# A change to a kernel

A Trainium2 kernel in Tile for eight cores. Each change is traced through the code before it is run; then its result is given, and at the end why.

## The inputs

From the reference program:

~~~python
kernel_name = 'mk_early_fusion_d1_tok_img256_r4_ac461f'
~~~

The reference program's inputs, by name, type and shape, before any split over the cores:

~~~text
x: bfloat16 [4, 64, 128, 64]
txt: bfloat16 [4, 512, 64]
L0_tok_W: bfloat16 [64, 1152]
L0_attn_ln_gamma: bfloat16 [64]
L0_attn_ln_beta: bfloat16 [64]
L0_attn_Wq: bfloat16 [64, 64]
L0_attn_bq: bfloat16 [64]
L0_attn_Wk: bfloat16 [64, 64]
L0_attn_bk: bfloat16 [64]
L0_attn_Wv: bfloat16 [64, 64]
L0_attn_bv: bfloat16 [64]
L0_attn_Wpos: bfloat16 [64, 64]
L0_attn_u_bias: bfloat16 [4, 16]
L0_attn_v_bias: bfloat16 [4, 16]
L0_attn_Wout: bfloat16 [64, 64]
L0_attn_bout: bfloat16 [64]
L0_ffn_Wq_pk: bfloat16 [64, 512]
L0_ffn_pk_keys: bfloat16 [2, 64, 8, 32]
L0_ffn_Wq: bfloat16 [64, 512]
L0_ffn_keys_table: bfloat16 [32768, 64]
L0_ffn_values_table: bfloat16 [32768, 64]
L0_ffn_Wo: bfloat16 [512, 64]
~~~

## The kernel

This version passes the check below.

~~~python
import numpy as np
import ml_dtypes
import concourse.bass as bass
from concourse import mybir
F32 = mybir.dt.float32
BF = mybir.dt.bfloat16
F16 = mybir.dt.float16
U8 = mybir.dt.uint8
I32 = mybir.dt.int32
ACT = mybir.ActivationFunctionType
ALU = mybir.AluOpType
AX = mybir.AxisListType
S = 1536
NT = 12
SHIFT = float(13.0 * np.log(2.0))
ETHR = float(2.0 ** -13)
EPS = 1e-5
GROUP = [list(range(8))]
def input_shard_spec():
    b = ("core_a", "core_b")
    return {
        "x": (b, None, None, None),
        "txt": (b, None, None),
        "L0_attn_Wq": (None, "hbm"),
        "L0_attn_bq": ("hbm",),
        "L0_attn_Wk": (None, "hbm"),
        "L0_attn_bk": ("hbm",),
        "L0_attn_Wv": (None, "hbm"),
        "L0_attn_bv": ("hbm",),
        "L0_attn_Wpos": (None, "hbm"),
        "L0_attn_u_bias": ("hbm", None),
        "L0_attn_v_bias": ("hbm", None),
        "L0_ffn_pk_keys": (None, None, "hbm", None),
        "L0_ffn_Wq": (None, "hbm"),
        "L0_ffn_keys_table": ("hbm", None),
        "L0_ffn_values_table": ("hbm", None),
        "L0_ffn_Wo": ("hbm", None),
    }
def _constants():
    t = np.arange(16)
    f = np.arange(9)
    dft = np.concatenate(
        [np.cos(2 * np.pi * np.outer(f, t) / 16) / 4, -np.sin(2 * np.pi * np.outer(f, t) / 16) / 4], 0
    ).astype(np.float16)
    freq = np.exp(np.arange(0, 64, 2, dtype=np.float32) * np.float32(-np.log(10000.0) / 64)).astype(np.float64)
    w = np.repeat(freq, 2)[:, None]
    c = (S - 1 - np.arange(S))[None, :]
    rot = np.concatenate([np.cos(w * c), np.sin(w * c)], 0).astype(np.float16)
    def pe(pos):
        a = w * pos[None, :]
        out = np.where((np.arange(64) % 2 == 0)[:, None], np.sin(a), np.cos(a))
        return out.astype(np.float16)
    pea = pe(np.arange(S).astype(np.float64))
    peb = pe(np.arange(S).astype(np.float64) - S)
    ii = np.zeros((128, 80), np.float16)
    for d in range(64):
        ii[d, d] = 1
        ii[64 + d, d] = 1
    p = np.arange(128)[:, None]
    ww = np.arange(129)[None, :]
    wm = np.stack([(p <= ww - 1), (p == ww)], 1).astype(np.uint8)
    jix = np.broadcast_to(np.arange(S, dtype=np.float32), (128, S)).copy()
    pix = np.arange(128, dtype=np.float32)[:, None].copy()
    idn = np.eye(128, dtype=np.float16)
    cmask = np.where(np.arange(128)[None, :] > np.arange(128)[:, None], -1e30, 0.0).astype(ml_dtypes.bfloat16)
    neg = np.zeros((128, 1), np.float32)
    neg[63] = -1.0
    neg[127] = -1.0
    return dict(dft=dft, rot=rot, pea=pea, peb=peb, ii=ii, wm=wm, jix=jix, pix=pix, idn=idn, neg=neg, cmask=cmask)
def kernel(tc, ins, outs):
    nc = tc.nc
    ins = {k: v[tuple(slice(None) for _ in v.shape)] for k, v in ins.items()}
    out = outs[0]
    C = _constants()
    cd = {k: nc.inline_tensor(v, name=f"cst_{k}") for k, v in C.items()}
    V, A, P, T = nc.vector, nc.scalar, nc.gpsimd, nc.tensor
    from contextlib import ExitStack
    with ExitStack() as es:
        res = es.enter_context(tc.sbuf_pool(name="res", bufs=1))
        wl_ = es.enter_context(tc.sbuf_pool(name="wl", bufs=1))
        psx = es.enter_context(tc.psum_pool(name="psx", bufs=4))
        psk = es.enter_context(tc.psum_pool(name="psk", bufs=2))
        ps1 = es.enter_context(tc.psum_pool(name="ps1", bufs=1))
        def X(shape=(128, 512), dt=F32):
            return psx.tile(list(shape), dt, name="X", tag="X")
        def K2(shape=(128, 512), dt=F32):
            return psk.tile(list(shape), dt, name="K2", tag="K2")
        def M(shape=(128, 512), dt=F32):
            return ps1.tile(list(shape), dt, name="M", tag="M")
        def R(shape, dt, name):
            return res.tile(shape, dt, name=name)
        def const(k, dt):
            t = R(list(C[k].shape), dt, "c_" + k)
            (nc.scalar if k == "dft" else nc.gpsimd).dma_start(out=t[:], in_=cd[k][:])
            return t
        es1 = es.enter_context(ExitStack())
        ph1 = es1.enter_context(tc.sbuf_pool(name="ph1", bufs=1))
        wk = es1.enter_context(tc.sbuf_pool(name="wk", bufs=2))
        def R1(shape, dt, name):
            return ph1.tile(shape, dt, name=name)
        warm = R1([1, 8], F32, "warm")
        V.memset(warm[:], 0.0)
        A.activation(out=warm[:], in_=warm[:], func=ACT.Exp)
        wl = R1([18, 64, 64], BF, "wl")
        nc.sync.dma_start(out=wl[:], in_=ins["L0_tok_W"].rearrange("e (k c) -> k e c", c=64))
        dft = const("dft", F16)
        xs = R1([128, 128, 64], BF, "xs")
        x0 = ins["x"][0]
        nc.scalar.dma_start(out=xs[0:64, :, :], in_=x0)
        nc.scalar.dma_start(out=xs[64:128, 0:120, :], in_=x0[:, 8:128, :])
        gb2 = R1([64, 2], BF, "gb2")
        nc.sync.dma_start(out=gb2[:, 0:1], in_=ins["L0_attn_ln_gamma"].unsqueeze(1))
        nc.sync.dma_start(out=gb2[:, 1:2], in_=ins["L0_attn_ln_beta"].unsqueeze(1))
        wcat = R1([64, 128], BF, "wcat")
        for i, n in enumerate(["Wq", "Wk", "Wv"]):
            nc.sync.dma_start(out=wcat[:, 32 * i : 32 * i + 32], in_=ins[f"L0_attn_{n}"])
        V.tensor_copy(out=wcat[:, 96:128], in_=wcat[:, 0:32])
        idn = R([128, 128], F16, "c_idn")
        nc.gpsimd.dma_start(out=idn[:], in_=cd["idn"][:])
        brow = R1([64, 2, 128], BF, "brow")
        V.memset(brow[:], 0.0)
        for i, n in enumerate(["bq", "bk", "bv", "bq"]):
            nc.sync.dma_start(out=brow[0:1, 0, 32 * i : 32 * i + 32], in_=ins[f"L0_attn_{n}"].unsqueeze(0))
        nc.sync.dma_start(out=brow[0:1, 1, 0:32], in_=ins["L0_attn_u_bias"].rearrange("h d -> (h d)").unsqueeze(0))
        nc.sync.dma_start(out=brow[0:1, 1, 96:128], in_=ins["L0_attn_v_bias"].rearrange("h d -> (h d)").unsqueeze(0))
        wpos = R1([64, 32], BF, "wpos")
        nc.sync.dma_start(out=wpos[:], in_=ins["L0_attn_Wpos"])
        txb = R1([128, 4, 64], BF, "txb")
        nc.gpsimd.dma_start(out=txb[:], in_=ins["txt"][0].rearrange("(t p) d -> p t d", p=128))
        idf = R1([64, 64], F32, "idf")
        V.tensor_copy(out=idf[:], in_=idn[0:64, 0:64])
        ii = const("ii", F16)
        wm = const("wm", U8)
        neg = const("neg", F32)
        rot = R1([128, S], F16, "rot")
        nc.gpsimd.dma_start(out=rot[:], in_=cd["rot"][:])
        xT = R1([128, S], F16, "xT")
        KA, KB, QA, QB, KC = [], [], [], [], []
        for h in range(2):
            KA.append(R1([128, S], F16, f"KA{h}"))
            KB.append(R1([128, S], F16, f"KB{h}"))
            QA.append(R1([128, S], F16, f"QA{h}"))
            QB.append(R1([128, S], F16, f"QB{h}"))
            KC.append(R1([128, S], F16, f"KC{h}"))
            nc.gpsimd.dma_start(out=KA[h][0:64, :], in_=cd["pea"][:])
            nc.gpsimd.dma_start(out=KB[h][0:64, :], in_=cd["peb"][:])
        for h in range(2):
            P.memset(KC[h][0:64, :], 0.0)
            for t_ in (QA, KA, QB, KB, KC):
                P.memset(t_[h][64:128, :], 0.0)
        P.memset(xT[64:128, :], 0.0)
        P.memset(xT[64:65, :], 1.0)
        tb_ = R([128, 4, 32, 128], BF, "tables")
        for h in range(4):
            ko, vo = (0, 64) if h % 2 == 0 else (64, 0)
            kt = ins["L0_ffn_keys_table"][h * 4096 : (h + 1) * 4096, :].rearrange("(c p) d -> p c d", p=128)
            vt = ins["L0_ffn_values_table"][h * 4096 : (h + 1) * 4096, :].rearrange("(c p) d -> p c d", p=128)
            nc.sync.dma_start(out=tb_[:, h, :, ko : ko + 64], in_=kt)
            nc.sync.dma_start(out=tb_[:, h, :, vo : vo + 64], in_=vt)
        woutb = R1([65, 64], BF, "woutb")
        nc.sync.dma_start(out=woutb[0:64, :], in_=ins["L0_attn_Wout"])
        nc.sync.dma_start(out=woutb[64:65, :], in_=ins["L0_attn_bout"].unsqueeze(0))
        pid_sp = nc.sync.partition_id()
        pid_v = nc.vector.partition_id()
        wpk = R1([64, 2, 128], BF, "wpk")
        hg = (pid_sp % 2) * 128
        for p in range(2):
            nc.sync.dma_start(out=wpk[:, p, :], in_=ins["L0_ffn_Wq_pk"][:, bass.ds(hg + p * 256, 128)])
        pkk = R1([64, 2, 128], BF, "pkk")
        nc.sync.dma_start(out=pkk[:], in_=ins["L0_ffn_pk_keys"].rearrange("p k h d -> k p (h d)"))
        wqf = R([128, 256], BF, "wqf")
        V.memset(wqf[64:128, :], 0.0)
        nc.sync.dma_start(out=wqf[0:64, :], in_=ins["L0_ffn_Wq"])
        wo = R([128, 4, 64], BF, "wo")
        V.memset(wo[:], 0.0)
        for h in range(4):
            bs = 64 if h % 2 == 0 else 0
            nc.sync.dma_start(out=wo[bs : bs + 64, h, :], in_=ins["L0_ffn_Wo"][h * 64 : (h + 1) * 64, :])
        A.copy(out=xs[64:128, 120:128, :], in_=xs[64:128, 119:120, :].broadcast_to([64, 8, 64]))
        weff = R1([128, 8, 64], F16, "weff")
        for half in range(2):
            pw = K2()
            pwv = pw[0:64, :].rearrange("p (e t) -> p e t", t=16)
            for e in range(32):
                T.matmul(pwv[:, e, :], lhsT=wl[:, 32 * half + e, :], rhs=dft[:], start=True, stop=True)
            for th in range(2):
                src = pwv[:, :, 8 * th : 8 * th + 8].rearrange("p e r -> p r e")
                dst = weff[64 * th : 64 * th + 64, :, 32 * half : 32 * half + 32]
                V.tensor_copy(out=dst, in_=src)
        hh = R([128, NT, 64], F32, "hh")
        ph = K2()
        phv = ph[:].rearrange("p (m e) -> p m e", e=64)
        hT = R1([64, 1024], F32, "hT")
        for q in range(2):
            pe_ = X()
            for r in range(8):
                T.matmul(
                    pe_[0:64, :],
                    lhsT=weff[:, r, :],
                    rhs=xs[:, r : 128 : 8, 32 * q : 32 * q + 32].rearrange("p n v -> p v n"),
                    start=(r == 0),
                    stop=(r == 7),
                )
            A.copy(out=hT[:, 512 * q : 512 * q + 512], in_=pe_[0:64, :])
        gb = R1([64, 65], F16, "gb")
        gf = R1([64, 1], F32, "gf")
        V.tensor_copy(out=gf[:], in_=gb2[:, 0:1])
        V.tensor_scalar(out=gb[:, 0:64], in0=idn[0:64, 0:64], scalar1=gf[:], scalar2=None, op0=ALU.mult)
        V.tensor_copy(out=gb[:, 64:65], in_=gb2[:, 1:2])
        e65 = R1([64, 65], F16, "e65")
        V.memset(e65[:], 0.0)
        V.memset(e65[0:1, 64:65], 1.0)
        pwm = X()
        T.matmul(pwm[0:65, 0:128], lhsT=gb[:], rhs=wcat[:], start=True, stop=False)
        T.matmul(pwm[0:65, 0:128], lhsT=e65[:], rhs=brow[:, 0, :], start=False, stop=False)
        T.matmul(pwm[0:65, 0:128], lhsT=e65[:], rhs=brow[:, 1, :], start=False, stop=True)
        wpad = R1([128, 2, 80], F16, "wpad")
        wkp = R1([128, 128], F16, "wkp")
        V.memset(wkp[:], 0.0)
        V.memset(wpad[:], 0.0)
        V.tensor_copy(out=wpad[0:65, :, 64:80], in_=pwm[0:65, 0:32].rearrange("p (a b) -> p a b", b=16))
        V.tensor_copy(out=wkp[0:65, :].rearrange("p (a b) -> p a b", b=32)[:, 2:4, 0:16], in_=pwm[0:65, 32:64].rearrange("p (a b) -> p a b", b=16))
        wvq = R1([65, 64], F16, "wvq")
        V.tensor_copy(out=wvq[:], in_=pwm[0:65, 64:128])
        wpos16 = R1([64, 32], F16, "wpos16")
        V.tensor_copy(out=wpos16[:], in_=wpos[:])
        qvT = R1([16, 2, 65], F16, "qvT")
        wpT = R1([16, 2, 128], F16, "wpT")
        for h in range(2):
            pq = X((16, 256), F16)
            T.transpose(pq[:, 0:65], wvq[:, 32 + 16 * h : 48 + 16 * h], idn[0:65, 0:65])
            T.transpose(pq[:, 128:192], wpos16[:, 16 * h : 16 * h + 16], idn[0:64, 0:64])
            V.tensor_copy(out=qvT[:, h, :], in_=pq[:, 0:65])
            V.tensor_copy(out=wpT[:, h, 0:64], in_=pq[:, 128:192])
            sv = pq[:, 128:192].rearrange("p (k two) -> p k two", two=2)
            dv = wpT[:, h, 64:128].rearrange("p (k two) -> p k two", two=2)
            V.tensor_scalar(out=dv[:, :, 0:1], in0=sv[:, :, 1:2], scalar1=-1.0, scalar2=None, op0=ALU.mult)
            V.tensor_copy(out=dv[:, :, 1:2], in_=sv[:, :, 0:1])
        pm = X()
        mw = R1([128, 2, 128], F16, "mw")
        V.memset(mw[:], 0.0)
        for h in range(2):
            T.matmul(pm[0:65, 128 * h : 128 * h + 128], lhsT=qvT[:, h, :], rhs=wpT[:, h, :], start=True, stop=True)
        V.tensor_copy(out=mw[0:65, :, :], in_=pm[0:65, 0:256].rearrange("p (h d) -> p h d", h=2))
        for m in range(8):
            T.transpose(phv[:, m, :], hT[:, 128 * m : 128 * m + 128], idf[:])
        V.tensor_copy(out=hh[:, 8:12, :], in_=txb[:])
        def bc(ap, n):
            return ap.unsqueeze(2).broadcast_to([ap.shape[0], ap.shape[1], n])
        def layernorm(src, dst, twice, a0, a1):
            n = a1 - a0
            sv = src[:, a0:a1, :]
            mu = wl_.tile([128, NT], F32, name="mu", bufs=2)
            sq = wl_.tile([128, NT, 64], F32, name="sq", bufs=2)
            var = wl_.tile([128, NT], F32, name="var", bufs=2)
            r1 = wl_.tile([128, NT], F32, name="r1", bufs=2)
            nm = wl_.tile([128, NT], F32, name="nm", bufs=2)
            A.activation(out=sq[:, 0:n, :], in_=sv, func=ACT.Square)
            V.tensor_reduce(out=mu[:, 0:n], in_=sv, op=ALU.add, axis=AX.X)
            V.tensor_scalar(out=mu[:, 0:n], in0=mu[:, 0:n], scalar1=-1.0 / 64, scalar2=None, op0=ALU.mult)
            xc = wl_.tile([128, 8, 64], F32, name="xc", bufs=2)
            for k in range(n):
                A.activation(out=xc[:, k, :], in_=src[:, a0 + k, :], func=ACT.Identity, bias=mu[:, k : k + 1])
            V.tensor_reduce(out=var[:, 0:n], in_=sq[:, 0:n, :], op=ALU.add, axis=AX.X)
            m_, a_ = (1.0 + EPS, EPS * EPS) if twice else (1.0, EPS)
            V.scalar_tensor_tensor(out=nm[:, 0:n], in0=mu[:, 0:n], scalar=m_, in1=mu[:, 0:n], op0=ALU.mult, op1=ALU.mult)
            V.scalar_tensor_tensor(out=var[:, 0:n], in0=var[:, 0:n], scalar=m_ / 64, in1=nm[:, 0:n], op0=ALU.mult, op1=ALU.subtract)
            V.tensor_scalar(out=var[:, 0:n], in0=var[:, 0:n], scalar1=0.0, scalar2=a_, op0=ALU.max, op1=ALU.add)
            seed = wl_.tile([128, NT], I32, name="seed", bufs=2)
            V.tensor_scalar(out=seed[:, 0:n], in0=var[:, 0:n].bitcast(I32), scalar1=1, scalar2=None, op0=ALU.logical_shift_right)
            V.tensor_scalar(out=r1[:, 0:n].bitcast(I32), in0=seed[:, 0:n], scalar1=-1.0, scalar2=float(0x5F3759DF), op0=ALU.mult, op1=ALU.add)
            for _ in range(2):
                V.tensor_tensor(out=nm[:, 0:n], in0=r1[:, 0:n], in1=r1[:, 0:n], op=ALU.mult)
                V.scalar_tensor_tensor(out=nm[:, 0:n], in0=nm[:, 0:n], scalar=-0.5, in1=var[:, 0:n], op0=ALU.mult, op1=ALU.mult)
                V.scalar_tensor_tensor(out=r1[:, 0:n], in0=nm[:, 0:n], scalar=1.5, in1=r1[:, 0:n], op0=ALU.add, op1=ALU.mult)
            for k in range(0, n, 4):
                e = min(k + 4, n)
                V.tensor_tensor(out=dst[:, a0 + k : a0 + e, :], in0=xc[:, k:e, :], in1=bc(r1[:, k:e], 64), op=ALU.mult)
        def transpose_tokens(src, dst, qs=(0, 1, 2)):
            for q in qs:
                pt = X((64, 512), F16)
                for k in range(4):
                    T.transpose(pt[:, 128 * k : 128 * k + 128], src[:, 4 * q + k, :], idn[:])
                A.copy(out=dst[0:64, 512 * q : 512 * q + 512], in_=pt[:])
        xh = R1([128, NT, 64], F16, "xh")
        layernorm(hh, xh, True, 8, 12)
        transpose_tokens(xh, xT, (2,))
        V.tensor_copy(out=hh[:, 0:8, :], in_=phv)
        layernorm(hh, xh, True, 0, 8)
        transpose_tokens(xh, xT, (0, 1))
        for n in range(3):
            sl = slice(512 * n, 512 * n + 512)
            pk = X()
            T.matmul(pk[:], lhsT=wkp[:], rhs=xT[:, sl], start=True, stop=True)
            A.copy(out=KA[0][64:80, sl], in_=pk[64:80, :])
            A.copy(out=KA[1][64:80, sl], in_=pk[96:112, :])
        def proj_a(h, n):
            sl = slice(512 * n, 512 * n + 512)
            pr = X()
            T.matmul(pr[:], lhsT=mw[:, h, :], rhs=xT[:, sl], start=True, stop=True)
            t1 = wk.tile([128, 512], F16, name="t1", bufs=3)
            V.tensor_tensor(out=t1[:], in0=pr[:], in1=rot[:, sl], op=ALU.mult)
            return h, n, t1
        def proj_b(h, n, t1):
            sl = slice(512 * n, 512 * n + 512)
            pq2 = X()
            T.matmul(pq2[0:80, :], lhsT=wpad[:, h, :], rhs=xT[:, sl], start=True, stop=False)
            T.matmul(pq2[0:80, :], lhsT=ii[:], rhs=t1[:], start=False, stop=True)
            A.copy(out=QA[h][0:80, sl], in_=pq2[0:80, :])
            if n == 2:
                V.memset(QB[h][0:64, S - 1 : S], 0.0)
                V.tensor_copy(out=QB[h][0:64, 0 : S - 1], in_=QA[h][0:64, 1:S])
                V.tensor_copy(out=QB[h][64:80, :], in_=QA[h][64:80, :])
        for h in range(2):
            P.tensor_copy(out=KB[h][64:80, :], in_=KA[h][64:80, :])
            P.tensor_copy(out=KC[h][64:80, :], in_=KA[h][64:80, :])
        todo = []
        for h in range(2):
            for n in range(3):
                todo.append(proj_a(h, n))
                if len(todo) > 1:
                    proj_b(*todo.pop(0))
        proj_b(*todo.pop(0))
        pv = X()
        for m in range(NT):
            T.matmul(pv[:, 32 * m : 32 * m + 32], lhsT=xT[0:65, 128 * m : 128 * m + 128], rhs=wvq[:, 0:32], start=True, stop=True)
        va = R1([128, NT, 2, 17], BF, "va")
        V.memset(va[:, :, :, 16:17], 1.0)
        V.tensor_copy(out=va[:, :, :, 0:16], in_=pv[:, 0:384].rearrange("p (m h d) -> p m h d", h=2, d=16))
        zer = R([128, 408], BF, "zer")
        V.memset(zer[:], 0.0)
        gs = R([128, 512], F16, "gs")
        P.memset(gs[64:128, :], 0.0)
        gd = R([128, 4, 4096], F16, "gd")
        def pk_weights():
            wpkT = R1([128, 2, 64], F16, "wpkT")
            w16 = R1([64, 2, 2, 128], F16, "w16")
            V.tensor_copy(out=w16[:, 0, :, :], in_=wpk[:])
            V.tensor_copy(out=w16[:, 1, :, :], in_=pkk[:])
            ptw = M((128, 2, 2, 64), F16)
            for a in range(2):
                for p in range(2):
                    T.transpose(ptw[:, a, p, :], w16[:, a, p, :], idn[0:64, 0:64])
            c63 = R1([128, 2], F32, "c63")
            V.tensor_copy(out=c63[:], in_=ptw[:, 0, :, 63])
            for p in range(2):
                V.tensor_scalar(out=wpkT[:, p, :], in0=ptw[:, 0, p, :], scalar1=c63[:, p : p + 1], scalar2=None, op0=ALU.subtract)
            kbd = R1([128, 2, 4, 64], F16, "kbd")
            V.memset(kbd[:], 0.0)
            for h in range(4):
                hs = slice(32 * h, 32 * h + 32)
                V.tensor_copy(out=kbd[hs, :, h, :], in_=ptw[hs, 1, :, :])
            pg = M((64, 512))
            pgv = pg[:].rearrange("q (h p k) -> q h p k", h=4, p=2)
            for p in range(2):
                kf = kbd[:, p, :, :]
                T.matmul(pgv[:, :, p, :], lhsT=wpkT[:, p, :], rhs=kf, start=True, stop=True)
            A.copy(out=gs[0:64, :], in_=pg[:])
            pg2 = M((128, 256))
            for p in range(2):
                T.matmul(pg2[64 * p : 64 * p + 64, :], lhsT=wpkT[:, p, :], rhs=kbd[:, p, :, :].rearrange("q h k -> q (h k)"), start=True, stop=True)
            gn = R([128, 256], F16, "gn")
            V.tensor_scalar(out=gn[:], in0=pg2[:], scalar1=neg[:], scalar2=None, op0=ALU.add)
            for h in range(4):
                P.tensor_copy(
                    out=gd[0:64, h, :].rearrange("p (a b) -> p a b", b=64),
                    in_=gn[0:64, 64 * h : 64 * h + 64].unsqueeze(1).broadcast_to([64, 64, 64]),
                )
                P.tensor_copy(
                    out=gd[64:128, h, :].rearrange("p (a b) -> p a b", b=64),
                    in_=gn[64:128, 64 * h : 64 * h + 64].unsqueeze(2).broadcast_to([64, 64, 64]),
                )
        onesf = R([128, 1], F32, "onesf")
        P.memset(onesf[:], 1.0)
        def unsafe_rows(recip, width, name):
            ok = R([128, width], F32, name + "_ok")
            V.tensor_scalar(out=ok[:], in0=recip, scalar1=1e-30, scalar2=None, op0=ALU.is_ge)
            V.scalar_tensor_tensor(out=ok[:], in0=recip, scalar=1e25, in1=ok[:], op0=ALU.is_le, op1=ALU.mult)
            cnt = M((1, 64))
            T.matmul(cnt[0:1, 0:width], lhsT=onesf[:], rhs=ok[:], start=True, stop=True)
            tot = R([1, 1], F32, name + "_tot")
            V.tensor_reduce(out=tot[:], in_=cnt[0:1, 0:width], op=ALU.add, axis=AX.X)
            flag = R([1, 1], I32, name + "_flag")
            V.tensor_scalar(out=flag[:], in0=tot[:], scalar1=-1.0, scalar2=float(128 * width), op0=ALU.mult, op1=ALU.add)
            return nc.values_load(flag[0:1, 0:1], min_val=0, max_val=128 * width)
        def softmax_rows(row, scale, fb, idx, values, dv):
            mx = fb.tile([128, 1], F32, name="mx")
            V.tensor_reduce(out=mx[:], in_=row[:], op=ALU.max, axis=AX.X)
            V.tensor_scalar(out=mx[:], in0=mx[:], scalar1=-scale, scalar2=None, op0=ALU.mult)
            pr = fb.tile([128, S], BF, name="frow_p")
            A.activation(out=pr[:], in_=row[:], func=ACT.Exp, scale=scale, bias=mx[:])
            prT = fb.tile([128, S], BF, name="frow_t")
            for b0 in range(0, S, 512):
                ptp = X((128, 512), BF)
                for c in range(b0, b0 + 512, 128):
                    T.transpose(ptp[:, c - b0 : c - b0 + 128], pr[:, c : c + 128], idx[:])
                A.copy(out=prT[:, b0 : b0 + 512], in_=ptp[:])
            acc = M()
            for J in range(NT):
                T.matmul(acc[:, 0 : dv + 1], lhsT=prT[:, 128 * J : 128 * J + 128], rhs=values(J), start=(J == 0), stop=(J == NT - 1))
            rr = fb.tile([128, 1], F32, name="frr")
            V.reciprocal(rr[:], acc[:, dv : dv + 1])
            return acc, rr
        def positions(fb):
            jix = fb.tile([128, S], F32, name="jix")
            nc.sync.dma_start(out=jix[:], in_=cd["jix"][:])
            pix = fb.tile([128, 1], F32, name="pix")
            nc.sync.dma_start(out=pix[:], in_=cd["pix"][:])
            idx = fb.tile([128, 128], BF, name="fidb")
            A.copy(out=idx[:], in_=idn[:])
            return jix, pix, idx
        av = ps1.tile([128, 512], F32, name="av", tag="AV")
        avv = av[:, 0:408].rearrange("p (h m d) -> p h m d", h=2, d=17)
        T.matmul(av[:, 0:408], lhsT=zer[:, 0:128], rhs=zer[:, 0:408], start=True, stop=False)
        for J in range(NT):
            if J == 2:
                pk_weights()
            js = slice(128 * J, 128 * J + 128)
            for h in range(2):
                pt = wk.tile([128, S], BF, name="pt1", tag="pt1", bufs=3)
                w0 = 0 if J > 0 else 1
                i0 = 128 * J - 1 + w0
                i1 = 128 * J + 128
                mwin = K2()
                mv = mwin[:, 0:258].rearrange("p (a b) -> p a b", a=2)
                T.matmul(mv[:, 0, w0:129], lhsT=KA[h][:, js], rhs=QA[h][:, i0:i1], start=True, stop=True)
                T.matmul(mv[:, 1, w0:129], lhsT=KC[h][:, js], rhs=QA[h][:, i0:i1], start=True, stop=True)
                for b0 in range(0, S, 512):
                    b1 = b0 + 512
                    xt = X()
                    e = min(max(i1, b0), b1)
                    if e > b0:
                        T.matmul(xt[:, 0 : e - b0], lhsT=KB[h][:, js], rhs=QB[h][:, b0:e], start=True, stop=True)
                    if e < b1:
                        T.matmul(xt[:, e - b0 : 512], lhsT=KA[h][:, js], rhs=QA[h][:, e:b1], start=True, stop=True)
                    c0, c1 = max(i0, b0), min(i1, b1)
                    if c0 < c1:
                        q0 = w0 + c0 - i0
                        q1 = w0 + c1 - i0
                        V.copy_predicated(xt[:, c0 - b0 : c1 - b0], wm[:, 0, q0:q1], mv[:, 0, q0:q1])
                        V.copy_predicated(xt[:, c0 - b0 : c1 - b0], wm[:, 1, q0:q1], mv[:, 1, q0:q1])
                    A.activation(out=pt[:, b0:b1], in_=xt[:], func=ACT.Exp, scale=0.125)
                for I in range(NT):
                    T.matmul(
                        avv[:, h, I, :],
                        lhsT=pt[:, 128 * I : 128 * I + 128],
                        rhs=va[:, J, h, :],
                        start=False,
                        stop=(J == NT - 1 and h == 1 and I == NT - 1),
                    )
        rl = R1([128, 2, NT], F32, "rl")
        V.reciprocal(rl[:], avv[:, :, :, 16])
        cx = R1([128, NT, 32], F16, "cx")
        for h in range(2):
            V.tensor_tensor(out=cx[:, :, 16 * h : 16 * h + 16], in0=avv[:, h, :, 0:16], in1=bc(rl[:, h, :], 16), op=ALU.mult)
        every = R1([128, 8, 384], F16, "every")
        bad1 = unsafe_rows(rl[:].rearrange("p h m -> p (h m)"), 24, "g1")
        with tc.If(bad1 != 0):
            with tc.sbuf_pool(name="fb1", bufs=1) as fb:
                for h in range(2):
                    jix, pix, idx = positions(fb)
                    with tc.For_i(0, NT) as I:
                        isl = bass.ds(I * 128, 128)
                        row = fb.tile([128, S], F32, name="frow")
                        msk = fb.tile([128, S], U8, name="fmsk")
                        for k_, q_, op in ((KB, QB, None), (KA, QA, ALU.is_le), (KC, QA, ALU.is_equal)):
                            if op is not None:
                                V.tensor_scalar(out=msk[:], in0=jix[:], scalar1=pix[:], scalar2=None, op0=op)
                            for b0 in range(0, S, 512):
                                xr = X()
                                T.matmul(xr[:], lhsT=q_[h][:, isl], rhs=k_[h][:, b0 : b0 + 512], start=True, stop=True)
                                if op is None:
                                    A.copy(out=row[:, b0 : b0 + 512], in_=xr[:])
                                else:
                                    V.copy_predicated(row[:, b0 : b0 + 512], msk[:, b0 : b0 + 512], xr[:])
                            if op is ALU.is_le:
                                V.tensor_scalar(out=pix[:], in0=pix[:], scalar1=1.0, scalar2=None, op0=ALU.add)
                        V.tensor_scalar(out=pix[:], in0=pix[:], scalar1=127.0, scalar2=None, op0=ALU.add)
                        acc, rr = softmax_rows(row, 0.125, fb, idx, lambda J: va[:, J, h, :], 16)
                        V.tensor_scalar(out=cx[:, bass.ds(I, 1), 16 * h : 16 * h + 16].rearrange("p o d -> p (o d)"), in0=acc[:, 0:16], scalar1=rr[:], scalar2=None, op0=ALU.mult)
        with tc.collective(replica_groups=GROUP, shared_outs=[every[:]], sems=1) as cc:
            (recv,) = cc.sems
            inc = cc.remote_dma_broadcast_einops(every[:], cx[:].rearrange("p m d -> p (m d)"), remote_sem=recv, repeat="R p f -> S p R f")
            cc.wait_inc(recv, inc, acquire=[every[:]])
        pb = (pid_v // 2) * 2
        cxa = R1([128, NT, 2, 32], F16, "cxa")
        V.tensor_copy(out=cxa[:].rearrange("p m g d -> p g m d"), in_=every[:, bass.ds(pb, 2), :].rearrange("p g (m d) -> p g m d", d=32))
        cT = R1([65, S], F16, "cT")
        V.memset(cT[64:65, :], 1.0)
        transpose_tokens(cxa[:].rearrange("p m g d -> p m (g d)"), cT)
        for q in range(3):
            po = X()
            pov = po[:, 0:256].rearrange("p (m d) -> p m d", d=64)
            for k in range(4):
                m = 4 * q + k
                T.matmul(pov[:, k, :], lhsT=cT[:, 128 * m : 128 * m + 128], rhs=woutb[:], start=True, stop=True)
            V.tensor_tensor(out=hh[:, 4 * q : 4 * q + 4, :], in0=pov, in1=hh[:, 4 * q : 4 * q + 4, :], op=ALU.add)
        es1.close()
        ph2 = es.enter_context(tc.sbuf_pool(name="ph2", bufs=1, reuse_waits="tile"))
        es2 = es.enter_context(ExitStack())
        wk = es2.enter_context(tc.sbuf_pool(name="wk2", bufs=2, reuse_waits="tile"))
        def R2(shape, dt, name):
            return ph2.tile(shape, dt, name=name)
        xf = R2([128, NT, 64], F16, "xf")
        xfT = R2([128, S], F16, "xfT")
        P.memset(xfT[64:128, :], 0.0)
        layernorm(hh, xf, False, 0, 4)
        transpose_tokens(xf, xfT, (0,))
        y = R2([128, NT, 64], F32, "y")
        qT = R2([128, 4, S], BF, "qT")
        for h in range(4):
            zb = 64 if h % 2 == 0 else 0
            P.memset(qT[zb : zb + 64, h, :], 0.0)
        yb = R2([128, 768], BF, "yb")
        ya0 = R2([128, 8, 512], BF, "ya0")
        ya1 = R2([128, 8, 256], BF, "ya1")
        XX = [R2([128, S], F16, f"XX{h}") for h in range(4)]
        KV = [R2([128, S], BF, f"KV{h}") for h in range(4)]
        VA = [R2([128, NT, 65], BF, f"VA{h}") for h in range(4)]
        for h in range(4):
            P.memset(VA[h][:, :, 64:65], 1.0)
        NC = [16, 8, 5, 4, 3, 2, 2, 2]
        rz = R2([128, NT, 4], F32, "rz")
        rz8 = R2([128, NT, 4], F32, "rz8")
        cmask = R2([128, 128], BF, "cmask")
        nc.scalar.dma_start(out=cmask[:], in_=cd["cmask"][:])
        idb = R2([128, 128], BF, "idb")
        V.tensor_copy(out=idb[:], in_=idn[:])
        def ln_rest():
            layernorm(hh, xf, False, 4, 12)
            transpose_tokens(xf, xfT, (1, 2))
            P.tensor_scalar(out=y[:], in0=hh[:], scalar1=0.5, scalar2=None, op0=ALU.mult)
        def q_proj(n):
            for pr_ in range(2):
                pq3 = M()
                T.matmul(pq3[:], lhsT=wqf[:, 128 * pr_ : 128 * pr_ + 128], rhs=xfT[:, 512 * n : 512 * n + 512], start=True, stop=True)
                A.copy(out=qT[0:64, 2 * pr_, 512 * n : 512 * n + 512], in_=pq3[0:64, :])
                V.tensor_copy(out=qT[64:128, 2 * pr_ + 1, 512 * n : 512 * n + 512], in_=pq3[64:128, :])
        def topk(blk, heads=(0, 4)):
            f0, n = blk
            ha, hb = heads
            nh = hb - ha
            U = wk.tile([128, 4, 4, 128], F16, name="U", bufs=2)
            for h in range(nh):
                src = xf[:, f0 : f0 + n, 0:63]
                P.tensor_copy(out=U[:, 0:n, h, 0:63], in_=src)
                P.tensor_copy(out=U[:, 0:n, h, 64:127], in_=src)
            t16 = wk.tile([128, 4, 8, 16], F32, name="t16", bufs=1)
            for k in range(n):
                tt = f0 + k
                psim = M()
                T.matmul(psim[:, 0 : 128 * nh], lhsT=xfT[:, 128 * tt : 128 * tt + 128], rhs=gs[:, 128 * ha : 128 * hb], start=True, stop=True)
                sim = wk.tile([128, 512], F32, name="sim")
                A.copy(out=sim[:, 0 : 128 * nh], in_=psim[:, 0 : 128 * nh])
                for g in range(2 * nh):
                    sv = sim[:, 64 * g : 64 * g + 64]
                    V.max(out=t16[:, k, g, 0:8], in_=sv)
                    V.match_replace(out=sv, in_to_replace=t16[:, k, g, 0:8], in_values=sv, imm_value=-1e30)
                    V.max(out=t16[:, k, g, 8:16], in_=sv)
                    if g % 2 == 1:
                        yield
            m = nh * n
            cand = wk.tile([128, 16, 50], F32, name="cand", bufs=1)
            tv = t16[:, 0:n, 0 : 2 * nh, :].rearrange("q k (h p) c -> q (k h) p c", p=2) if nh == 4 else t16[:, 0, 0 : 2 * nh, :].rearrange("q (h p) c -> q h p c", p=2)
            off = 0
            for a, c in enumerate(NC):
                V.tensor_tensor(
                    out=cand[:, 0:m, off : off + c],
                    in0=tv[:, :, 1, 0:c],
                    in1=tv[:, :, 0, a : a + 1].broadcast_to([128, m, c]),
                    op=ALU.add,
                )
                off += c
            V.tensor_tensor(out=cand[:, 0:m, off : off + 8], in0=tv[:, :, 0, 8:16], in1=tv[:, :, 1, 0:1].broadcast_to([128, m, 8]), op=ALU.add)
            yield
            c16 = wk.tile([128, 16, 16], F32, name="c16", bufs=1)
            for g in range(m):
                V.max(out=c16[:, g, 0:8], in_=cand[:, g, :])
                V.match_replace(out=cand[:, g, :], in_to_replace=c16[:, g, 0:8], in_values=cand[:, g, :], imm_value=-1e30)
                V.max(out=c16[:, g, 8:16], in_=cand[:, g, :])
                if g % 2 == 1:
                    yield
            th = wk.tile([128, 16, 1], F32, name="th")
            cm = c16[:, 0:m, :]
            thm = th[:, 0:m, :]
            V.tensor_scalar(out=thm, in0=cm[:, :, 0:1], scalar1=-19.0, scalar2=None, op0=ALU.add)
            V.tensor_tensor(out=thm, in0=thm, in1=cm[:, :, 15:16], op=ALU.max)
            V.tensor_scalar(out=thm, in0=thm, scalar1=SHIFT, scalar2=None, op0=ALU.add)
            thv = thm.rearrange("q (k h) o -> q k h o", h=nh)
            V.tensor_copy(out=U[:, 0:n, 0:nh, 63:64], in_=thv)
            V.tensor_tensor(out=U[:, 0:n, 0:nh, 127:128], in0=thv, in1=U[:, 0:n, 0:nh, 63:64], op=ALU.subtract)
            for h in range(nh):
                ptu = M((128, 512), F16)
                for k in range(n):
                    T.transpose(ptu[:, 128 * k : 128 * k + 128], U[:, k, h, :], idn[:])
                A.copy(out=XX[ha + h][:, 128 * f0 : 128 * (f0 + n)], in_=ptu[:, 0 : 128 * n])
            V.tensor_tensor(out=cm, in0=cm, in1=thm.broadcast_to([128, m, 16]), op=ALU.subtract)
            A.activation(out=cm, in_=cm, func=ACT.Exp)
            zz = wk.tile([128, 16], F32, name="zz")
            V.tensor_reduce(out=zz[:, 0:m], in_=cm, op=ALU.add, axis=AX.X)
            V.reciprocal(rz[:, f0 : f0 + n, ha:hb], zz[:, 0:m].rearrange("q (k h) -> q k h", h=nh))
            V.tensor_scalar(out=rz8[:, f0 : f0 + n, ha:hb], in0=rz[:, f0 : f0 + n, ha:hb], scalar1=0.125, scalar2=None, op0=ALU.mult)
            yield
        def attn(blk, h, gate):
            f0, n = blk
            kb = 0 if h % 2 == 0 else 64
            w_ = 128 * n
            q0 = 128 * f0
            state = {}
            nj = f0 + n
            def av(J, pt, a0):
                if J == 0:
                    state["av"] = ps1.tile([128, 512], F32, name="av2", tag="AV")
                    T.matmul(state["av"][:, 0 : 65 * n], lhsT=zer[:, 0:128], rhs=zer[:, 0 : 65 * n], start=True, stop=False)
                avq = state["av"][:, 0 : 65 * n].rearrange("q (k d) -> q k d", d=65)
                for k in range(a0 // 128, n):
                    T.matmul(
                        avq[:, k, :], lhsT=pt[:, 128 * k : 128 * k + 128], rhs=VA[h][:, J, :], start=False,
                        stop=(J == nj - 1 and k == n - 1),
                    )
            prev = None
            for J in range(nj):
                while J >= f0 and gate not in closed:
                    yield False
                xt = X()
                a0 = max(0, 128 * J - q0)
                T.matmul(
                    xt[:, a0:w_], lhsT=KV[h][:, 128 * J : 128 * J + 128],
                    rhs=qT[:, h, q0 + a0 : q0 + w_], start=True, stop=(J < f0),
                )
                if J >= f0:
                    T.matmul(xt[:, a0 : a0 + 128], lhsT=cmask[:], rhs=idb[:], start=False, stop=True)
                pt = wk.tile([128, 512], BF, name="pt2", tag="pt2", bufs=4)
                A.activation(out=pt[:, a0:w_], in_=xt[:, a0:w_], func=ACT.Exp, scale=rz8[:, J, h : h + 1])
                if prev is not None:
                    av(*prev)
                prev = (J, pt, a0)
                yield True
            av(*prev)
            avq = state["av"][:, 0 : 65 * n].rearrange("q (k d) -> q k d", d=65)
            rl2 = rall[:, h, f0 : f0 + n]
            V.reciprocal(rl2, avq[:, :, 64])
            o2 = wk.tile([128, 4, 64], F32, name="o2")
            V.tensor_tensor(out=o2[:, 0:n, :], in0=avq[:, :, 0:64], in1=bc(rl2, 64), op=ALU.mult)
            yy = y[:, f0 : f0 + n, :]
            P.tensor_tensor(out=yy, in0=yy, in1=o2[:, 0:n, :], op=ALU.add)
            yield True
        rall = R2([128, 4, NT], F32, "rall")
        closed = set()
        tq = []
        kvps = {}
        vaq = []
        def finish_va(bi, h):
            f0, n = BLK[bi]
            vb = 64 if h % 2 == 0 else 0
            pvv = M()
            pv3 = pvv[:, 0 : 64 * n].rearrange("q (k d) -> q k d", d=64)
            for k in range(n):
                tt = f0 + k
                T.matmul(pv3[:, k, :], lhsT=KV[h][:, 128 * tt : 128 * tt + 128], rhs=wo[:, h, :], start=True, stop=True)
            V.tensor_tensor(out=VA[h][:, f0 : f0 + n, 0:64], in0=pv3, in1=bc(rz[:, f0 : f0 + n, h], 64), op=ALU.mult)
            closed.add((bi, h))
        def t_piece(now):
            for it in tq:
                if it["ready"] <= now:
                    break
            else:
                return False
            bi, h, g, w = it["id"]
            f0, n = BLK[bi]
            w_ = 128 * n
            per = 512 // w_
            key = (bi, h)
            if key not in kvps:
                kvps[key] = [K2(), 0]
            ent = kvps[key]
            for u in range(per):
                c = g * 4 * per + it["q"] * per + u
                v = it["q"] * per + u
                T.matmul(ent[0][:, 0:w_], lhsT=tb_[:, h, c, :], rhs=w[:, w_ * v : w_ * v + w_], start=(ent[1] == 0), stop=(ent[1] == 31))
                ent[1] += 1
            it["q"] += 1
            if it["q"] == 4:
                tq.remove(it)
            if ent[1] == 32:
                V.tensor_copy(out=KV[h][:, 128 * f0 : 128 * f0 + w_], in_=ent[0][:, 0:w_])
                vaq.append((bi, h))
            return True
        def group(bi, h, g, now, pool):
            f0, n = BLK[bi]
            w_ = 128 * n
            cols = slice(128 * f0, 128 * (f0 + n))
            per = 512 // w_
            e = wk.tile([128, 2048], F16, name="e", bufs=3)
            for q in range(4):
                xt = X()
                for u in range(per):
                    c = g * 4 * per + q * per + u
                    T.matmul(xt[:, w_ * u : w_ * u + w_], lhsT=gd[:, h, 128 * c : 128 * c + 128], rhs=XX[h][:, cols], start=True, stop=True)
                A.activation(out=e[:, 512 * q : 512 * q + 512], in_=xt[:], func=ACT.Exp)
                if q == 1 and vaq:
                    finish_va(*vaq.pop(0))
                t_piece(now)
                if len(tq) > 4:
                    t_piece(now)
            w = wk.tile([128, 2048], F16, name="w", bufs=6)
            V.tensor_scalar(out=w[:], in0=e[:], scalar1=ETHR, scalar2=None, op0=ALU.is_ge)
            eng = P if pool else V
            eng.tensor_tensor(out=w[:], in0=e[:], in1=w[:], op=ALU.mult)
            tq.append(dict(id=(bi, h, g, w), q=0, ready=now + (4 if pool else 2)))
        def run(gen):
            for _ in gen:
                pass
        def exchange(dst, a0, a1):
            src = yb[:, 64 * a0 : 64 * a1]
            V.tensor_copy(out=src, in_=y[:, a0:a1, :].rearrange("p m d -> p (m d)"))
            with tc.collective(replica_groups=GROUP, shared_outs=[dst[:]], sems=1) as cc:
                (recv,) = cc.sems
                inc = cc.remote_dma_broadcast_einops(dst[:], src, remote_sem=recv, repeat="R p f -> S p R f")
                cc.wait_inc(recv, inc, acquire=[dst[:]])
            for b in range(4):
                fo = wk.tile([128, 8, 64], BF, name="fo", bufs=8)
                fv = fo[:, 0 : a1 - a0, :]
                V.tensor_tensor(out=fv.rearrange("p m d -> p (m d)"), in0=dst[:, 2 * b, :], in1=dst[:, 2 * b + 1, :], op=ALU.add)
                (nc.sync if b % 2 == 0 else nc.scalar).dma_start(out=out[b].rearrange("(m p) d -> p m d", p=128)[:, a0:a1, :], in_=fv)
        BLK = [(0, 1), (1, 1), (2, 2), (4, 2), (6, 2), (8, 4)]
        aq = []
        def att_step():
            while aq:
                r = next(aq[0], None)
                if r is None:
                    aq.pop(0)
                    continue
                return r
            return False
        now = 0
        credit = 0.0
        owed = 0.0
        jobs = []
        for j in range(1, len(BLK)):
            jobs.append([j, topk(BLK[j])])
        steps_left = sum(6 * BLK[j][1] + 2 for j in range(1, len(BLK)))
        tile_groups = 8 * (NT - BLK[-1][1])
        def topk_step():
            while jobs:
                if next(jobs[0][1], None) is None and jobs[0][1].gi_frame is None:
                    jobs.pop(0)
                    continue
                return True
            return False
        for bi, blk in enumerate(BLK):
            f0, n = blk
            while jobs and jobs[0][0] <= bi:
                topk_step()
            ng = 2 * n
            tot = 4 * ng
            i = 0
            rate = 1.1 * 4 * (f0 + n + 1) / tot
            for h in range(4):
                aq.append(attn(blk, h, (bi, h)))
                if bi == 0:
                    for hh_ in (range(2) if h == 0 else range(h + 1, min(h + 2, 4))):
                        run(topk(blk, (hh_, hh_ + 1)))
                for g in range(ng):
                    pool = (ng == 8 and g in (1, 4)) or (ng == 4 and g in (0, 2)) or (ng == 2 and g == 0)
                    group(bi, h, g, now, pool)
                    now += 1
                    i += 1
                    if bi == 0 and h == 0 and g == 0:
                        ln_rest()
                        q_proj(0)
                    credit = min(credit + rate, 3.0)
                    while credit >= 1.0:
                        if not att_step():
                            break
                        credit -= 1.0
                    if bi > 0 or h >= 2:
                        owed += 1.08 * steps_left / tile_groups * (2.0 if bi == 0 else 1.0)
                        while owed >= 1.0 and topk_step():
                            owed -= 1.0
            if bi == 2:
                q_proj(1)
            if bi == 3:
                q_proj(2)
        while tq or vaq or aq:
            now += 1
            t_piece(10 ** 9)
            if vaq:
                finish_va(*vaq.pop(0))
            att_step()
        es2.close()
        bad2 = unsafe_rows(rall[:].rearrange("p h m -> p (h m)"), 48, "g2")
        with tc.If(bad2 != 0):
            with tc.sbuf_pool(name="fb2", bufs=1) as fb:
                P.tensor_scalar(out=y[:], in0=hh[:], scalar1=0.5, scalar2=None, op0=ALU.mult)
                idq = fb.tile([128, 128], F32, name="idq")
                A.copy(out=idq[:], in_=idn[:])
                for h in range(4):
                    kb = 0 if h % 2 == 0 else 64
                    kn = fb.tile([128, S], F32, name="kn")
                    ks = fb.tile([128, 128], F32, name="ks")
                    V.memset(ks[:], 0.0)
                    jix, pix, idx = positions(fb)
                    with tc.For_i(0, NT) as J:
                        jsl = bass.ds(J * 128, 128)
                        ka_ = X((128, 512), BF)
                        kst = fb.tile([128, 128], BF, name="kst")
                        A.copy(out=kst[:], in_=KV[h][:, jsl])
                        T.transpose(ka_[:, 0:128], kst[:], idb[:])
                        V.tensor_scalar(
                            out=ks[:, kb : kb + 64], in0=ka_[:, kb : kb + 64], scalar1=rz8[:, bass.ds(J, 1), h : h + 1].rearrange("p o d -> p (o d)"),
                            scalar2=None, op0=ALU.mult,
                        )
                        kt_ = X()
                        T.transpose(kt_[:, 0:128], ks[:], idq[:])
                        A.copy(out=kn[:, jsl], in_=kt_[:, 0:128])
                    with tc.For_i(0, NT) as I:
                        isl = bass.ds(I * 128, 128)
                        qf = fb.tile([128, 128], F32, name="qf")
                        A.copy(out=qf[:], in_=qT[:, h, isl])
                        row = fb.tile([128, S], F32, name="frow")
                        msk = fb.tile([128, S], U8, name="fmsk")
                        V.tensor_scalar(out=msk[:], in0=jix[:], scalar1=pix[:], scalar2=None, op0=ALU.is_le)
                        V.tensor_scalar(out=pix[:], in0=pix[:], scalar1=128.0, scalar2=None, op0=ALU.add)
                        V.memset(row[:], -1e30)
                        for b0 in range(0, S, 512):
                            xr = X()
                            T.matmul(xr[:], lhsT=qf[:], rhs=kn[:, b0 : b0 + 512], start=True, stop=True)
                            V.copy_predicated(row[:, b0 : b0 + 512], msk[:, b0 : b0 + 512], xr[:])
                        acc, rr = softmax_rows(row, 1.0, fb, idx, lambda J: VA[h][:, J, :], 64)
                        yi = y[:, bass.ds(I, 1), :].rearrange("p o d -> p (o d)")
                        V.scalar_tensor_tensor(out=yi, in0=acc[:, 0:64], scalar=rr[:], in1=yi, op0=ALU.mult, op1=ALU.add)
        wk = es.enter_context(tc.sbuf_pool(name="wk3", bufs=8, reuse_waits="tile"))
        exchange(ya0, 0, 8)
        exchange(ya1, 8, 12)
~~~

## The check

Each version is built for the chip and then run in the instruction-level simulator with its race detector on. The run must end, and the outputs must be finite and agree with the reference within bounds. A version can fail by a data race, a semaphore race, a deadlock, NaN or inf, wrong values, a read of memory that it has not written, or a refusal by the build. The simulator fills memory that was never written with NaN and refuses most reads of bytes that still belong to an earlier tile. Tile gives a tile its slot at its first write; tiles of one tag take their slots in the order in which the code first writes them, while other ready work may be reordered; a deadlock over slots is found when the kernel is built. The race detector takes semaphore waits and drains, with what follows from them, as order. Queue order serves between TensorE's matmuls and transposes, except in the row-tile case below; on another engine it does not order a compute instruction's write after an earlier compute instruction's read, whatever the distance. It also counts as data races, when nothing orders them, two engines on one PSUM bank and 32-partition quadrant, reads included; two matmuls from different row tiles of one tiling mode into one bank and quadrant; and two Pool instructions in which different Q7 cores both read or both write the same 16 partitions, the cores being counted from each operand's start partition. A wait on an engine's compute instruction covers its earlier compute instructions. Most reads of SBUF or PSUM bytes last written under another tensor's name are refused, padding included.

## Change 1, to the kernel above

~~~diff
--- before.py
+++ after.py
@@ -545,7 +545,7 @@
                 src = xf[:, f0 : f0 + n, 0:63]
                 P.tensor_copy(out=U[:, 0:n, h, 0:63], in_=src)
                 P.tensor_copy(out=U[:, 0:n, h, 64:127], in_=src)
-            t16 = wk.tile([128, 4, 8, 16], F32, name="t16", bufs=1)
+            t16 = wk.tile([128, 32, 16], F32, name="t16", bufs=1)
             for k in range(n):
                 tt = f0 + k
                 psim = M()
@@ -554,14 +554,14 @@
                 A.copy(out=sim[:, 0 : 128 * nh], in_=psim[:, 0 : 128 * nh])
                 for g in range(2 * nh):
                     sv = sim[:, 64 * g : 64 * g + 64]
-                    V.max(out=t16[:, k, g, 0:8], in_=sv)
-                    V.match_replace(out=sv, in_to_replace=t16[:, k, g, 0:8], in_values=sv, imm_value=-1e30)
-                    V.max(out=t16[:, k, g, 8:16], in_=sv)
+                    V.max(out=t16[:, 2 * nh * k + g, 0:8], in_=sv)
+                    V.match_replace(out=sv, in_to_replace=t16[:, 2 * nh * k + g, 0:8], in_values=sv, imm_value=-1e30)
+                    V.max(out=t16[:, 2 * nh * k + g, 8:16], in_=sv)
                     if g % 2 == 1:
                         yield
             m = nh * n
             cand = wk.tile([128, 16, 50], F32, name="cand", bufs=1)
-            tv = t16[:, 0:n, 0 : 2 * nh, :].rearrange("q k (h p) c -> q (k h) p c", p=2) if nh == 4 else t16[:, 0, 0 : 2 * nh, :].rearrange("q (h p) c -> q h p c", p=2)
+            tv = t16[:, 0 : 2 * m, :].rearrange("q (x p) c -> q x p c", p=2)
             off = 0
             for a, c in enumerate(NC):
                 V.tensor_tensor(
@@ -723,7 +723,7 @@
                 fv = fo[:, 0 : a1 - a0, :]
                 V.tensor_tensor(out=fv.rearrange("p m d -> p (m d)"), in0=dst[:, 2 * b, :], in1=dst[:, 2 * b + 1, :], op=ALU.add)
                 (nc.sync if b % 2 == 0 else nc.scalar).dma_start(out=out[b].rearrange("(m p) d -> p m d", p=128)[:, a0:a1, :], in_=fv)
-        BLK = [(0, 1), (1, 1), (2, 2), (4, 2), (6, 2), (8, 4)]
+        BLK = [(0, 2), (2, 2), (4, 4), (8, 4)]
         aq = []
         def att_step():
             while aq:
~~~

### Trace

1. The hunks, in the diff's order:
 - `t16` changes from `[128, 4, 8, 16]` to `[128, 32, 16]`, F32, tag `t16`, bufs=1. The size stays at 2048 bytes per partition.
 - The `V.max` / `V.match_replace` rows become `2 * nh * k + g`.
 - `tv` becomes one view over `t16[:, 0 : 2 * m, :]`, feeding `cand`.
 - `BLK` goes from six blocks to four: (0,2), (2,2), (4,4), (8,4). This reaches every use of `bi`, `n`, `ng`, `per`, the gates, and the tags e, w, K2, M and AV.

2. Does the flat `t16` keep the order (k, h, p)? With nh=4, n=4: k=0 writes rows 0–7, k=3 writes 24–31. m=16, so the view covers rows 0–31, with x = 4k+h and p = g%2. The later `"q (k h) o -> q k h o"` with h=nh reads x the same way. With nh=1, n=2, which is new at bi=0: k=0 writes rows 0,1 and k=1 writes rows 2,3; m=2 and the view covers 0–3. The old `t16[:, 0, ...]` branch would have covered only k=0. Every row read is written first, by both `V.max` calls. This closes.

3. Do the other `topk` writes fit the new first block? `U[:, 0:n, h, ...]` has n=2 of 4. `XX[ha + h][:, 0:256]` and `rz[:, 0:2, ha:hb]` take 256 columns and a (2,1) view of `zz`. `xf` and `xfT` for tokens 0–3 come from `layernorm(hh, xf, False, 0, 4)` and `transpose_tokens(xf, xfT, (0,))` before the loop. Tokens 4–11 come from `ln_rest()` at bi=0, h=0, g=0, while block jobs run only from h >= 2. Closed.

4. Can the new start jam the K2, e or w slots? At n=2, w_=256, per=2, ng=4: four groups × four pieces × two matmuls = 32, matching `ent[1] == 31`. First trips: groups at now=0,1,2,3 enter `tq` with ready 4,3,6,5. Group 1 drains at now=3, group 0 at 4, group 3 at 5, group 2 at 6. The queue stays within four entries, under the six slots of w. At n=4, per=1, ng=8: 8×4×1 = 32. One accumulator per head is finished before a third opens on this count. No jam appears here.

5. Who writes `qT` before `attn` reads it? The writers of the data halves are `q_proj(0)` (columns 0–511, at bi=0), `q_proj(1)` under `if bi == 2:` (512–1023) and `q_proj(2)` under `if bi == 3:` (1024–1535). Both of the latter stand after the head loop of their block. Blocks 0 and 1 (tokens 0–3) need columns 0–511 only, which are written. Block 2 is now (4,4): q0=512, w_=512. Its `T.matmul` takes `rhs=qT[:, h, q0 + a0 : q0 + w_]`, that is 512:1024, in code before `q_proj(1)`. Before the change, index 2 was (2,2), so the call preceded block (4,2).

6. Does an attention step of block 2 really run inside its own loop? Rate at bi=2 is 1.1·4·9/32 = 1.2375 per group over 32 groups. All earlier attention work is 4×3 + 4×5 = 32 yields, most of it spent by rates 0.825 and 1.375 over 16 groups each. The last bi=1 gate closes within a few groups of bi=2. Then `attn((4,4), 0, ...)` at J=0 satisfies J < f0, so `while J >= f0 and gate not in closed` does not hold it. The read is issued well before the 32 groups end.

7. What do those bytes hold? For h=0, `P.memset(qT[zb : zb + 64, h, :], 0.0)` writes partitions 64–127 only. Partitions 0–63 of columns 512–1023 have no write under `qT` at that point. A dependency on a write later in the code cannot make the read wait; that write waits for the read instead. `ph2` opens after `es1.close()`, so its space can be what `ph1` held. By sizes, `qT` lies about 7.5 to 19.5 KiB into `ph2`, where `ph1` had `wl` and then the 16 KiB `xs`, if both pools start at one base. The read then meets bytes of an earlier tile; otherwise it meets bytes never written, NaN in the simulator.

8. Does the last block share this? Block (8,4) is bi=3 and reads columns 1024–1535 inside its loop, while `q_proj(2)` comes after it. The same fault occurs a second time. `exchange` and the fallback are untouched.

9. Weighing: the `t16` rewrite is sound and no slot fault was found. The certain fault is the read of unwritten `qT` columns by block 2's first score matmul, on every schedule since program order fixes it. The forecast is a refused read of another tile's or unwritten bytes, with NaN in second place should the bytes be virgin and let through.

Verdict before the run: it reads memory that it has not written, or goes out of bounds (chance of passing: 2 in 100).

### Result

The version read memory that it had not written, or went out of bounds.

~~~text
concourse.bass_interp.WorkerFailure: Worker process crashed during simulation: 1 (exit code 1), 2 (exit code 1), 3 (exit code 1), 4 (exit code 1), 5 (exit code 1), 6 (exit code 1), 7 (exit code 1), 8 (exit code 1)
Worker 1 raised RuntimeError: Attempt to read data for sbuf tensor qT_1554 (id: 142) accessed memory that's potentially conflicting with
- xs_122 (line 100, id: 9)
(The other workers' errors are in this exception's `raised`, and on stderr.)
~~~

## Trying a fix

Steps 5 and 7 found it: worker 1's refused tensor `qT_1554` (id 142) is the unwritten `qT` half, over bytes of `xs_122` (line 100, id 9). Step 8 names the second place. The projections must follow the shortened `BLK`, so both guards move one block earlier.

~~~diff
--- before.py
+++ after.py
@@ -779,7 +779,7 @@
                         while owed >= 1.0 and topk_step():
                             owed -= 1.0
+            if bi == 1:
+                q_proj(1)
             if bi == 2:
-                q_proj(1)
-            if bi == 3:
                 q_proj(2)
         while tq or vaq or aq:
~~~

`q_proj(1)` now precedes every `attn` of (4,4), and `q_proj(2)` every one of (8,4). `ln_rest()` has already filled `xfT` at bi=0. No tile is added, and `M()` is finished within each projection. The group patterns ng=4 and ng=8, and the step from one to the other, ran before the change. The remaining risk is the start at ng=4, with `topk` at nh=1, n=2, where the views of `t16` and `zz` fit by count. Chance of passing: 90 in 100.

The patched version passed the check.

The run confirms that the moved guards suffice in the simulator; the patched version was not run on a chip. The patch cures the fault: all four blocks and the flat `t16` stay, and no wait is added beyond the data dependency. By the code, calling both projections right after `q_proj(0)` should serve as well, since `ln_rest()` has filled `xfT` by then; that was not run. No run tested the second guard alone.

## Why change 1 failed

A block's score matmul must come, in program order, after the `q_proj` that writes its columns: Tile makes a read wait only for writes earlier in the code. The rule comes from the code (`q_proj(n)` writes 512 columns) and from the check's refusal of bytes last written under another tensor's name.

Before the change, the order held because the blocks up to index 2, `(2, 2)`, stayed within columns 0–511 and index 3, `(4, 2)`, within columns 0–1023, so `q_proj(1)` preceded `(4, 2)` and `q_proj(2)` preceded `(8, 4)`.

A chip would be harmed too (not run): the code feeds leftover bytes into the scores as queries.

The trace in hindsight. The forecast was right. Steps 5 to 7 decided it. Recounting gives 1.2375 for the rate, 32 earlier yields, and 7.5 to 19.5 KiB for `qT`; head 0's columns 512–1023 then sit at 8.5 to 9.5 KiB, inside `xs` after the 8 KiB `wl`.

The placement in step 7 rested on an assumed common pool base; the message bears it out and settles the choice between stale bytes and NaN. Step 8's second fault, block `(8, 4)` before `q_proj(2)`, was not reached by the failing run; the patched version does not have it, because that call now ends index 2 and the block is index 3. The pass also agrees with steps 2 to 4, which found no fault in the `t16` views, the other `topk` writes or the slots.

To carry over. When a block list is regrouped, check each call keyed to a block index, such as `if bi == 2:`, against the columns that the blocks now up to and including that index read before the call.
